# A change to a kernel

A Trainium2 kernel in raw Bass. Each change is traced through the code before it is run; then its result is given, and at the end why.

## The inputs

The reference program's inputs, by name, type and shape:

~~~text
L0_attn_a_hidden_states: float32 [2, 512, 256]
L0_attn_a_x_proj_w: float32 [48, 256]
L0_attn_a_dt_proj_w: float32 [256, 16]
L0_attn_a_dt_proj_b: float32 [256]
L0_attn_a_A_log: float32 [256, 16]
L0_attn_a_D: float32 [256]
L0_attn_b_gamma: float32 [256]
L0_attn_b_Wq: float32 [256, 2048]
L0_attn_b_Wkv: float32 [256, 256]
L0_attn_b_Wo: float32 [2048, 256]
L0_ffn_gate_w: float32 [16, 256]
L0_ffn_Wg: float32 [16, 256, 128]
L0_ffn_Wu: float32 [16, 256, 128]
L0_ffn_Wd: float32 [16, 128, 256]
L0_ffn_sWg: float32 [256, 256]
L0_ffn_sWu: float32 [256, 256]
L0_ffn_sWd: float32 [256, 256]
L1_attn_a_Wq: float32 [2048, 256]
L1_attn_a_Wk: float32 [512, 256]
L1_attn_a_Wv: float32 [512, 256]
L1_attn_a_Wo: float32 [256, 2048]
L1_attn_b_wq: float32 [256, 2048]
L1_attn_b_wk: float32 [256, 2048]
L1_attn_b_wv: float32 [256, 2048]
L1_attn_b_wo: float32 [2048, 256]
L1_ffn_gate_w: float32 [64, 256]
L1_ffn_w_gate: float32 [64, 256, 176]
L1_ffn_w_up: float32 [64, 256, 176]
L1_ffn_w_down: float32 [64, 176, 256]
L1_ffn_sw_gate: float32 [256, 352]
L1_ffn_sw_up: float32 [256, 352]
L1_ffn_sw_down: float32 [352, 256]
~~~

## The kernel

This version passes the check below. Parts that the changes do not touch are left out, as marked.

~~~python
from contextlib import ExitStack
import concourse.bass as bass
from concourse import mybir
F32 = mybir.dt.float32
BF16 = mybir.dt.bfloat16
F32R = mybir.dt.float32r
ALU = mybir.AluOpType
ACT = mybir.ActivationFunctionType
AX = mybir.AxisListType
P = 128
T, H = 1024, 256
SEQ = 512
NSEQ = T // SEQ
NT, NC = T // P, H // P
EPS = 1e-5
HEADS = 16
# ... lines 17 to 30 left out
        self.sem = nc.alloc_semaphore(f"{name}_{nc.next_id()}")
# ... lines 32 to 36 left out
def wait(eng, count, n, i=0, per=0):
    if isinstance(i, int):
        n += i * per
        if n > 0:
            eng.wait_ge(count.sem, n + count.prime)
    else:
        assert n + count.prime > 0, (count.sem, n)
        eng.wait_ge(count.sem, i * per + (n + count.prime))
# ... lines 45 to 47 left out
class Norm:
# ... lines 49 to 51 left out
        self.stats, self.moments, self.rooted, self.over, self.normed, self.turned = (
            Count(nc, n) for n in ("stats", "moments", "rooted", "over", "normed", "turned"))
# ... lines 54 to 64 left out
    def vector(self, dve):
        g, half = self.g, NT // 2
        for r in range(self.rounds):
            src = g.xn if r else g.x
            for h in range(2):
                if r:
                    dve.wait_ge(self.normed.sem, NT + half * (h - 1))
                for t in range(h * half, (h + 1) * half):
                    dve.bn_stats(g.bn[:, t, :], src[:, t, :]).then_inc(self.stats.sem, 1)
# ... lines 74 to 76 left out
            for h in range(2):
# ... lines 78 to 81 left out
                dve.wait_ge(self.moments.sem, NT * r + (h + 1) * half)
                for t in range(h * half, (h + 1) * half):
                    dve.tensor_scalar(g.xn[:, t, :], src[:, t, :], g.mv[:, t, 0:1], g.rstd[:, t:t + 1],
                                      ALU.subtract, ALU.mult).then_inc(self.normed.sem, 1)
# ... lines 86 to 93 left out
    def keep(self, eng, s, c):
        src, dst = self.turn[:, c, s * SEQ:(s + 1) * SEQ], self.g.xt[:, c, s * SEQ:(s + 1) * SEQ]
        gamma = None if self.gamma is None else self.gamma[:, c:c + 1]
        eng.wait_ge(self.turned.sem, (s * NC + c + 1) * (NT // 2))
# ... lines 98 to 103 left out
    def scalar(self, act):
        g, half = self.g, NT // 2
        for r in range(self.rounds):
            for h in range(2):
                cut = slice(h * half, (h + 1) * half)
                act.wait_ge(self.moments.sem, NT * r + (h + 1) * half)
# ... lines 110 to 113 left out
        for s in range(NSEQ):
            for c in range(NC):
                if s == 0:
                    self.keep(act, 0, c)
                if self.split:
                    act.wait_ge(self.kept[s].sem, c + 1)
                    cut = slice(s * SEQ, (s + 1) * SEQ)
                    act.activation(g.xh[:, c, cut], g.xt[:, c, cut], ACT.Copy).then_inc(self.high.sem, 1)
    def tensor(self, pe):
        g, half = self.g, NT // 2
        for s in range(NSEQ):
            for c in range(NC):
                for t in range(s * half, (s + 1) * half):
                    pe.wait_ge(self.normed.sem, NT * (self.rounds - 1) + t + 1)
                    pe.transpose(self.turn[:, c, t * P:(t + 1) * P], g.xn[:, t, c * P:(c + 1) * P],
                                 g.ident[:, :]).then_inc(self.turned.sem, 1)
def selective_scan(nc, g, d):
# ... lines 131 to 158 left out
    ):
        norm = Norm(nc, g, wide)
# ... lines 161 to 163 left out
        def _(sp):
            sp.dma_start(xw[:, :, :], d["xw"]).then_inc(c["loaded"].sem, 16)
            sp.dma_start(dtw[:, :], d["dtw"]).then_inc(c["loaded"].sem, 16)
            sp.dma_start(vecs[:, :], d["vecs"]).then_inc(c["loaded"].sem, 16)
            sp.dma_start(pick1[:, :], d["pick"]).then_inc(c["loaded"].sem, 16)
        @block.gpsimd
        def _(pool):
            pool.wait_ge(c["loaded"].sem, 64)
            pool.tensor_copy(pick[:, :, :], pick1[:, :].unsqueeze(2).broadcast_to([3 * HALF, HALF, P])) \
                .then_inc(c["selected"].sem, 1)
            for dc in range(NC):
                pool.wait_ge(c["relu"].sem, dc + 1)
                pool.wait_ge(c["lg"].sem, dc + 1)
                pool.tensor_tensor(relu[:, dc, :], relu[:, dc, :], lg[:, dc, :], ALU.add).then_inc(c["main"].sem, 1)
# ... lines 178 to 187 left out
        def _(pe):
            norm.tensor(pe)
            norm.wait_xt(pe)
            pe.wait_ge(c["loaded"].sem, 64)
# ... lines 192 to 235 left out
            for t in range(NT):
# ... lines 237 to 241 left out
                last.then_inc(c["turned"].sem, 1)
        @block.scalar
        def _(act):
            norm.scalar(act)
            for s in range(NSEQ):
                act.wait_ge(c["projected"].sem, s + 1)
                act.activation(rows[:, s * SEQ:(s + 1) * SEQ], acc[0:XROWS, 0, s * SEQ:(s + 1) * SEQ],
                               ACT.Copy).then_inc(c["rows"].sem, 1)
            act.wait_ge(c["loaded"].sem, 64)
# ... lines 251 to 266 left out
            act.wait_ge(c["ready"].sem, NC)
            act.sem_inc(c["copied"].sem, c["copied"].prime)
            with act.Fori(0, N_STATE // 2) as i:
                for k in range(2):
# ... lines 271 to 274 left out
                    for which, to in enumerate((bs, cs)):
# ... lines 276 to 280 left out
                        act.activation(to[:, k, :], wide[:, which, :], ACT.Copy).then_inc(c["copied"].sem, 1)
        @block.vector
        def _(dve):
            norm.vector(dve)
            norm.wait_xt(dve)
# ... lines 286 to 305 left out
            for dc in range(NC):
# ... lines 307 to 310 left out
                dve.tensor_tensor(du[:, dc, :], delta[:, dc, :], g.xt[:, dc, :], ALU.mult).then_inc(c["ready"].sem, 1)
            dve.wait_ge(c["ready"].sem, NC)
            dve.sem_inc(c["state"].sem, c["state"].prime)
            with dve.Fori(0, N_STATE // 2) as i:
                for k in range(2):
# ... lines 316 to 323 left out
                    for dc in range(NC):
                        wait(dve, c["driven"], 2 * k + dc + 1, i, 4)
                        wait(dve, c["read"], 2 * k + dc - 3, i, 4)
                        dve.tensor_tensor_scan(state[:, k, dc, :], decay[:, k, dc, :], drive[:, k, dc, :], 0.0,
                                               ALU.mult, ALU.add).then_inc(c["state"].sem, 1)
            for dc in range(NC):
                wait(dve, c["summed"], 2 * N_STATE - NC + dc + 1)
                wait(dve, c["read"], 2 * N_STATE)
                for s in range(NSEQ):
                    cut = slice(s * SEQ, (s + 1) * SEQ)
                    dve.scalar_tensor_tensor(state[:, 0, dc, cut], g.xt[:, dc, cut], dvec[:, dc:dc + 1],
                                             acc[:, dc, cut], ALU.mult, ALU.add).then_inc(c["gated"].sem, 1)
            for t in range(0, NT, 2):
                dve.wait_ge(c["turned"].sem, t + 2)
                x2 = g.x[:, t:t + 2, :].rearrange("p a h -> p (a h)")
                dve.tensor_tensor(x2, x2, wide[:, t // 4, (t % 4) * H:(t % 4 + 2) * H], ALU.add)
    finish(nc, [*c.values(), *norm.counts])
def mixture(nc, g, d):
# ... lines 342 to 348 left out
    with (
# ... lines 350 to 353 left out
        sbuf(nc, "wd", [P, 2, H], F32) as wd,
        sbuf(nc, "wd_hi", [P, 2, H], F32R) as wd_hi,
        sbuf(nc, "wd_lo", [P, 2, H], F32R) as wd_lo,
# ... lines 357 to 367 left out
        psum(nc, "outs", [P, NT, H], F32) as outs,
        nc.Block() as block,
    ):
        norm = Norm(nc, g, outs[:, :, :].rearrange("p (c a) h -> p c (a h)", c=NC), split=True)
        @block.sync
        def _(sp):
            sp.dma_start(router[:, :, :], d["router0"]).then_inc(c["loaded"].sem, 16)
            with sp.Fori(0, NU0 // 2) as i:
                for k in range(2):
                    src = d["w0"][bass.ds(2 * i + k, 1)].rearrange("o p n -> p (o n)")
                    wait(sp, c["gu_low"], k - 1, i, 2)
                    sp.dma_start(gu[:, k, :], src[:, 0:GU]).then_inc(gu_full[k].sem, 16)
                    wait(sp, c["d_low"], k - 1, i, 2)
                    sp.dma_start(wd[:, k, :], src[:, GU:]).then_inc(d_full[k].sem, 16)
        @block.tensor
        def _(pe):
            pe.sem_inc(c["down"].sem, c["down"].prime)
            pe.sem_inc(c["inner"].sem, c["inner"].prime)
            norm.tensor(pe)
            pe.wait_ge(c["loaded"].sem, 16)
            norm.wait_xt(pe)
# ... lines 389 to 393 left out
            def gate_up(i, n):
                k = n % 2
                wait(pe, c["gu_low"], n + 1, i, 2)
                for s in range(NSEQ):
                    if isinstance(i, int) and i == n == 0:
                        norm.wait_parts(pe, s)
                    wait(pe, c["prod"], 2 * n - 1 + s, i, 4)
                    cut = slice(s * SEQ, (s + 1) * SEQ)
                    for which, to in enumerate((gate, up)):
                        for kc in range(NC):
                            col = slice((which * NC + kc) * FF0, (which * NC + kc + 1) * FF0)
                            pe.matmul(to[:, s, :], gu_hi[:, k, col], g.xh[:, kc, cut], start=(kc == 0), stop=False)
                            pe.matmul(to[:, s, :], gu_hi[:, k, col], g.xl[:, kc, cut], start=False, stop=False)
                            last = pe.matmul(to[:, s, :], gu_lo[:, k, col], g.xh[:, kc, cut],
                                             start=False, stop=(kc == NC - 1))
                    last.then_inc(c["inner"].sem, 1)
            def down(i, n):
                k = n % 2
                wait(pe, c["d_low"], n + 1, i, 2)
                for t in range(NT):
# ... lines 414 to 417 left out
                    cut = slice(t * P, (t + 1) * P)
# ... lines 419 to 433 left out
        def _(act):
            for n in ("silu", "high", "gu_high", "d_high"):
                act.sem_inc(c[n].sem, c[n].prime)
            def split_gu(i, n):
                wait(act, gu_full[n % 2], 16 * (n // 2) + 16, i, 16)
                wait(act, c["inner"], 2 * n - 2, i, 4)
                act.activation(gu_hi[:, n % 2, :], gu[:, n % 2, :], ACT.Copy).then_inc(c["gu_high"].sem, 1)
            def split_d(i, n):
                wait(act, d_full[n % 2], 16 * (n // 2) + 16, i, 16)
                wait(act, c["down"], 2 * n - 2, i, 4)
                act.activation(wd_hi[:, n % 2, :], wd[:, n % 2, :], ACT.Copy).then_inc(c["d_high"].sem, 1)
            def inner_values(i, n):
# ... lines 446 to 449 left out
                for s in range(NSEQ):
                    wait(act, c["prod"], 2 * n + s + 1, i, 4)
                    wait(act, c["down"], 2 * n - 3 + s, i, 4)
                    act.activation(inner_hi[:, n % 2, s * SEQ:(s + 1) * SEQ], inner[:, s, :], ACT.Copy) \
                        .then_inc(c["high"].sem, 1)
            norm.scalar(act)
# ... lines 456 to 470 left out
        def _(pool):
            pool.sem_inc(c["gu_low"].sem, c["gu_low"].prime)
            pool.sem_inc(c["d_low"].sem, c["d_low"].prime)
            def split_gu(i, n):
                wait(pool, c["gu_high"], n + 1, i, 2)
                pool.tensor_tensor(gu_lo[:, n % 2, :], gu[:, n % 2, :], gu_hi[:, n % 2, :].bitcast(F32),
                                   ALU.subtract).then_inc(c["gu_low"].sem, 1)
            def split_d(i, n):
                wait(pool, c["d_high"], n + 1, i, 2)
                pool.tensor_tensor(wd_lo[:, n % 2, :], wd[:, n % 2, :], wd_hi[:, n % 2, :].bitcast(F32),
                                   ALU.subtract).then_inc(c["d_low"].sem, 1)
# ... lines 482 to 490 left out
        def _(dve):
            for n in ("prod", "low", "added"):
                dve.sem_inc(c[n].sem, c[n].prime)
            norm.vector(dve)
# ... lines 495 to 500 left out
            def inner_low(i, n, s):
                wait(dve, c["high"], 2 * n + s + 1, i, 4)
                cut = slice(s * SEQ, (s + 1) * SEQ)
                dve.tensor_tensor(inner_lo[:, n % 2, cut], inner[:, s, :], inner_hi[:, n % 2, cut].bitcast(F32),
                                  ALU.subtract).then_inc(c["low"].sem, 1)
            def add(i, n, half):
                for t in range(4 * half, 4 * half + 4):
# ... lines 508 to 512 left out
                    last = dve.scalar_tensor_tensor(g.x[:, t, :], outs[:, t, :], weight[:, t, e],
                                                    g.x[:, t, :], ALU.mult, ALU.add)
# ... lines 515 to 533 left out
            link(dve.tensor_scalar(total[:, :], total[:, :], 1e-6, None, ALU.add))
# ... lines 535 to 541 left out
            with dve.Fori(0, LAST) as i:
                for n in range(2):
# ... lines 544 to 546 left out
                    add(i, n, 0)
                    add(i, n, 1)
# ... lines 549 to 551 left out
            for n in range(2):
                add(LAST, n, 0)
                add(LAST, n, 1)
    finish(nc, [*c.values(), *norm.counts])
def attention(nc, g, d, name, kv_every, window, gamma=None, again=False):
    UNITS = HEADS * NSEQ
    U = 4 if kv_every == 4 else 2
    BODY = U * NSEQ
    LOOPS = HEADS // U - 1
    KVSLOTS = 2 if kv_every == 1 else 1
    NQ = SEQ // P
    groups = [[0, 1], [2, 3]] if window else [[0, 1], [2], [3]]
    NG = len(groups)
# ... lines 565 to 573 left out
    WIDTH = sum(width)
    def has_kv(m):
        return (m // NSEQ) % kv_every == 0
    def before(m, kind):
        if m < 0 and kv_every < HEADS:
            return before(m + BODY, kind) - before(BODY, kind)
        if m < 0:
            return m + NSEQ if kind == "rope" else NSEQ
        kv = sum(has_kv(j) for j in range(m))
        return kv if kind == "v" else m + kv
# ... lines 584 to 600 stand in the diff
        wq_lo = sb("wq_lo", [P, 2, NC, P], F32R)
        wk_hi = sb("wk_hi", [P, KVSLOTS, NC, P], F32R)
        wk_lo = sb("wk_lo", [P, KVSLOTS, NC, P], F32R)
        ropes = sb("ropes", [P, 2, 2, SEQ], F32)
        mask1 = sb("mask1", [P, 2, P], F32)
        mask = sb("mask", [P, 2, P], BF16)
        q = sb("q", [P, NSEQ, SEQ], F32)
        k = sb("k", [P, NSEQ, SEQ], F32)
        v = sb("v", [P, NSEQ, NQ, P], F32)
        swap = sb("swap", [P, 2, SEQ], F32)
        cosed = sb("cosed", [P, 2, SEQ], F32)
        prob = sb("prob", [P, NSEQ, WIDTH], F32)
        pt = sb("pt", [P, NSEQ, NQ, SEQ], F32)
        peak = sb("peak", [P, NSEQ, NQ], F32)
        sums = sb("sums", [P, NSEQ, NQ], F32)
        recip = sb("recip", [P, NSEQ, NQ], F32)
        o = sb("o", [P, HEADS, T], F32)
        banks = ctx.enter_context(psum(nc, "banks", [P, 8, SEQ], F32))
# ... lines 619 to 624 stand in the diff
        o_bank = banks[:, 7, :]
        v_bank = banks[:, 2, :] if VBANK else o_bank
        mover = ["v", "a"] if window else ["v", "v", "a"]
        def turned_by(n, gi):
            own = [j for j in range(NG) if mover[j] == mover[gi]]
            return c["pt_" + mover[gi]], n * len(own) + own.index(gi) + 1, BODY * len(own)
        @block.sync
        def _(sp):
            sp.dma_start(ropes[:, 0], d["rope_q"]).then_inc(c["loaded"].sem, 16)
            sp.dma_start(ropes[:, 1], d["rope_k"]).then_inc(c["loaded"].sem, 16)
            sp.dma_start(mask1[:, :, :], d["mask"].rearrange("p (a n) -> p a n", a=2)).then_inc(c["loaded"].sem, 16)
            def load(i, h):
                at = bass.ds(i * U + h, 1) if not isinstance(i, int) else slice(i * U + h, i * U + h + 1)
                wait(sp, c["wq_low"], h - 1, i, U)
                sp.dma_start(wq[:, h % 2], d[name + "_q"][at].rearrange("o p c n -> p (o c) n")) \
                    .then_inc(wq_full[h % 2].sem, 16)
                if has_kv(NSEQ * h) and kv_every < HEADS:
                    kvh = h // kv_every
                    at = bass.ds(i * (U // kv_every) + kvh, 1)
                    wait(sp, c["vproj"], NSEQ * (kvh + 1 - KVSLOTS), i, per_v)
                    sp.dma_start(wkv[:, kvh % KVSLOTS].rearrange("p a c n -> p (a c) n"),
                                 d[name + "_kv"][at].rearrange("o p a c n -> p (o a c) n")) \
                        .then_inc(kv_full[kvh % KVSLOTS].sem, 16)
            if kv_every == HEADS:
                sp.dma_start(wkv[:, 0].rearrange("p a c n -> p (a c) n"),
                             d[name + "_kv"][0:1].rearrange("o p a c n -> p (o a c) n")).then_inc(kv_full[0].sem, 16)
# ... lines 651 to 657 stand in the diff
                pe.sem_inc(c[n].sem, c[n].prime)
            norm.tensor(pe)
            norm.wait_parts(pe)
            pe.wait_ge(c["ready"].sem, 1)
            def rope_unit(i, m, which):
                s = m % NSEQ
                r = before(m, "rope") + which
                wait(pe, c["cosed"], r - 1, i, per_rope)
                if which == 0:
                    h = m // NSEQ
                    wait(pe, c["wq_low"], h + 1, i, U)
                    hi, lo = wq_hi[:, h % 2], wq_lo[:, h % 2]
                else:
                    kvh = m // NSEQ // kv_every
                    wait(pe, c["wk_low"], kvh + 1, i, U // kv_every)
                    hi, lo = wk_hi[:, kvh % KVSLOTS], wk_lo[:, kvh % KVSLOTS]
                cut = slice(s * SEQ, (s + 1) * SEQ)
                for kc in range(NC):
                    pe.matmul(p_bank[r % 2], hi[:, kc, :], g.xh[:, kc, cut], start=(kc == 0), stop=False)
                    pe.matmul(p_bank[r % 2], hi[:, kc, :], g.xl[:, kc, cut], start=False, stop=False)
                    last = pe.matmul(p_bank[r % 2], lo[:, kc, :], g.xh[:, kc, cut], start=False, stop=(kc == NC - 1))
                last.then_inc(c["proj"].sem, 1)
            def value_unit(i, m):
# ... lines 681 to 683 left out
                wait(pe, c["vkept"], before(m, "v"), i, per_v)
                if not VBANK:
                    wait(pe, c["okept"], m - 1, i, BODY)
# ... lines 687 to 692 left out
            def score(i, m, gi):
                s = m % NSEQ
                if gi == 0:
                    r = before(m + 1, "rope") if m >= 0 else 0
                    wait(pe, c["rotated"], r, i, per_rope)
                wait(pe, c["expd"], NG * (m - 1) + gi + 1, i, NG * BODY)
                for t in groups[gi]:
# ... lines 700 to 702 left out
                    lo = 0 if window and len(keys[t]) == 2 else 1
                    last = pe.matmul(out[:, (len(keys[t]) - 2 + lo) * P:], g.identb[:, :],
                                     mask[:, lo:, :].rearrange("p a n -> p (a n)"), start=False, stop=True)
                last.then_inc(c["scores"].sem, 1)
            def turn(i, n, gi):
# ... lines 708 to 718 left out
                last.then_inc(c["turned"].sem, 1)
            def sum_values(i, n):
# ... lines 721 to 724 left out
                wait(pe, c["okept"], n, i, BODY)
                wait(pe, c["vkept"], before(n + 1, "v"), i, per_v)
                if not VBANK:
                    m = min(n + 2, UNITS - i * BODY) if isinstance(i, int) else n + 2
                    wait(pe, c["vkept"], before(m, "v"), i, per_v)
                order = [0, 2, 1, 3] if window else list(range(NQ))
                for j, x in enumerate(order):
                    to = min(x + 2, NQ) * P if window else SEQ
                    last = pe.matmul(o_bank[:, x * P:to], v[:, s, x, :], pt[:, s, x, x * P:to],
                                     start=(j == 0), stop=(j == NQ - 1))
                last.then_inc(c["values"].sem, 1)
            def slot(i, n):
                static = isinstance(i, int)
                live = lambda m: not static or 0 <= i * BODY + m < UNITS
                kv = lambda m: has_kv(m) and (kv_every < HEADS or static and i * BODY + m < NSEQ)
# ... lines 740 to 746 left out
                    if kv(n + 3):
                        rope_unit(i, n + 3, 1)
                if live(n):
                    sum_values(i, n)
                if live(n + 2) and kv(n + 2):
                    value_unit(i, n + 2)
            for n in range(-3, 0):
                slot(0, n)
            with pe.Fori(0, LOOPS) as i:
                for n in range(BODY):
# ... lines 757 to 769 stand in the diff
            wait(eng, c["values"], n - 1, i, BODY)
            at = 0
            for t in groups[gi]:
                m = len(keys[t])
                src = t_bank[(NG * n + gi) % 2][:, at:at + m * P].rearrange("p (k q) -> p k q", q=P)
                dst = pt[:, s, keys[t][0]:keys[t][-1] + 1, t * P:(t + 1) * P]
                if mover[gi] == "v":
                    last = eng.tensor_copy(dst, src)
                else:
                    last = eng.activation(dst, src, ACT.Copy)
# ... lines 780 to 782 left out
        def _(act):
            for n in ("swapped", "expd", "pt_a", "okept", "vkept", "wq_high", "wk_high"):
                act.sem_inc(c[n].sem, c[n].prime)
            def weights_high(i, m):
                h = m // NSEQ
                wait(act, wq_full[h % 2], 16 * (h // 2) + 16, i, 16 * U // 2)
                wait(act, c["proj"], before(m - 3, "rope") + 1, i, per_rope)
                act.activation(wq_hi[:, h % 2], wq[:, h % 2], ACT.Copy).then_inc(c["wq_high"].sem, 1)
                if has_kv(m) and (kv_every < HEADS or m == 0):
                    kvh = h // kv_every
                    wait(act, kv_full[kvh % KVSLOTS], 16 * (kvh // KVSLOTS) + 16, i, 16 * (U // kv_every) // KVSLOTS)
                    wait(act, c["proj"], before((kvh - KVSLOTS) * kv_every * NSEQ + 1, "rope") + 2, i, per_rope)
                    act.activation(wk_hi[:, kvh % KVSLOTS], wkv[:, kvh % KVSLOTS, 0], ACT.Copy) \
                        .then_inc(c["wk_high"].sem, 1)
            def swap_halves(i, m, which):
                r = before(m, "rope") + which
                wait(act, c["proj"], r + 1, i, per_rope)
                wait(act, c["rotated"], r - 1, i, per_rope)
                act.activation(swap[0:P // 2, r % 2, :], p_bank[r % 2][P // 2:P, :], ACT.Copy)
                act.activation(swap[P // 2:P, r % 2, :], p_bank[r % 2][0:P // 2, :], ACT.Copy) \
                    .then_inc(c["swapped"].sem, 1)
            def exps(i, m, gi):
                s = m % NSEQ
                wait(act, c["peak"], NG * m + gi + 1, i, NG * BODY)
                wait(act, c["turned"], NG * (m - 2) + gi + 1, i, NG * BODY)
# ... lines 808 to 812 left out
            def slot(i, n):
                static = isinstance(i, int)
                live = lambda m: not static or 0 <= i * BODY + m < UNITS
                kv = lambda m: has_kv(m) and (kv_every < HEADS or static and i * BODY + m < NSEQ)
# ... lines 817 to 827 left out
                if live(n):
                    wait(act, c["values"], n + 1, i, BODY)
                    h = n // NSEQ
                    s = n % NSEQ
                    at = bass.ds(i * U + h, 1) if not static else slice(i * U + h, i * U + h + 1)
                    act.activation(o[:, at, s * SEQ:(s + 1) * SEQ].rearrange("p a n -> p (a n)"), o_bank,
                                   ACT.Copy).then_inc(c["okept"].sem, 1)
                if live(n + 2) and kv(n + 2):
                    m = n + 2
                    wait(act, c["vproj"], before(m, "v") + 1, i, per_v)
                    wait(act, c["values"], m - 1, i, BODY)
# ... lines 839 to 844 stand in the diff
            with act.Fori(0, LOOPS) as i:
                for n in range(BODY):
# ... lines 847 to 852 stand in the diff
            dve.wait_ge(c["loaded"].sem, 48)
            dve.tensor_scalar(mask[:, :, :], mask1[:, :, :], NEG, None, ALU.mult) \
                .then_inc(c["ready"].sem, 1)
            for n in ("cosed", "sined", "pt_v"):
                dve.sem_inc(c[n].sem, c[n].prime)
            def peaks(i, m, gi):
                s = m % NSEQ
                wait(dve, c["scores"], NG * m + gi + 1, i, NG * BODY)
                wait(dve, c["expd"], NG * (m - 2) + gi + 1, i, NG * BODY)
                for t in groups[gi]:
# ... lines 863 to 866 left out
            def recips(i, m, gi):
                s = m % NSEQ
                wait(dve, c["expd"], NG * m + gi + 1, i, NG * BODY)
                cut = slice(groups[gi][0], groups[gi][-1] + 1)
                dve.reciprocal(recip[:, s, cut], sums[:, s, cut]).then_inc(c["recip"].sem, 1)
            def rotate(i, m, which):
                r = before(m, "rope") + which
                wait(dve, c["swapped"], r + 1, i, per_rope)
                wait(dve, c["rotated"], r - 1, i, per_rope)
# ... lines 876 to 879 left out
            def slot(i, n):
                static = isinstance(i, int)
                live = lambda m: not static or 0 <= i * BODY + m < UNITS
                kv = lambda m: has_kv(m) and (kv_every < HEADS or static and i * BODY + m < NSEQ)
# ... lines 884 to 890 left out
                if live(n + 1):
                    recips(i, n + 1, NG - 1)
                if live(n + 3):
                    rotate(i, n + 3, 0)
                    if kv(n + 3):
                        rotate(i, n + 3, 1)
            for n in range(-3, 0):
                slot(0, n)
            with dve.Fori(0, LOOPS) as i:
                for n in range(BODY):
# ... lines 901 to 910 stand in the diff
                pool.sem_inc(c[n].sem, c[n].prime)
            def weights_low(i, m):
                h = m // NSEQ
                wait(pool, c["wq_high"], h + 1, i, U)
                pool.tensor_tensor(wq_lo[:, h % 2], wq[:, h % 2], wq_hi[:, h % 2].bitcast(F32), ALU.subtract) \
                    .then_inc(c["wq_low"].sem, 1)
                if has_kv(m) and (kv_every < HEADS or m == 0):
                    kvh = h // kv_every
                    k = kvh % KVSLOTS
                    wait(pool, c["wk_high"], kvh + 1, i, U // kv_every)
                    pool.tensor_tensor(wk_lo[:, k], wkv[:, k, 0], wk_hi[:, k].bitcast(F32), ALU.subtract) \
                        .then_inc(c["wk_low"].sem, 1)
            def norms(i, m, gi):
                s = m % NSEQ
                wait(pool, c["recip"], NG * m + gi + 1, i, NG * BODY)
                pool.sem_inc(c["turns"].sem, 1)
                for t in groups[gi]:
                    part = prob[:, s, cols[t]:cols[t] + len(keys[t]) * P]
                    last = pool.tensor_scalar(part, part, recip[:, s, t:t + 1], None, ALU.mult)
                last.then_inc(c["normed"].sem, 1)
            def rotated(i, m, which):
                s = m % NSEQ
                r = before(m, "rope") + which
                wait(pool, c["sined"], r + 1, i, per_rope)
                wait(pool, c["cosed"], r + 1, i, per_rope)
                wait(pool, c["scores"], NG * (m - 1), i, NG * BODY)
                pool.tensor_tensor((k if which else q)[:, s, :], cosed[:, r % 2, :], swap[:, r % 2, :], ALU.add) \
                    .then_inc(c["rotated"].sem, 1)
            def slot(i, n):
                static = isinstance(i, int)
                live = lambda m: not static or 0 <= i * BODY + m < UNITS
                kv = lambda m: has_kv(m) and (kv_every < HEADS or static and i * BODY + m < NSEQ)
# ... lines 943 to 954 left out
            with pool.Fori(0, LOOPS) as i:
                for n in range(BODY):
                    slot(i, n)
            for n in range(BODY):
                slot(LOOPS, n)
    finish(nc, [*c.values(), *norm.counts])
def capacity_mixture(nc, g, d):
    c = {n: Count(nc, n, p) for n, p in (
        ("loaded", 0), ("own_v", 0), ("logits", 0), ("shared_w", 0), ("peak", 0), ("expd", 0), ("masked", 0),
# ... lines 964 to 967 left out
        ("kept0", 4), ("kept1", 4), ("inner", 4), ("silu", 4), ("acted", 4), ("turned", 4), ("moved", 4),
# ... lines 969 to 971 left out
    BODY = 2
    LOOPS = NG1 // BODY - 1
    with ExitStack() as ctx:
        def sb(name, shape, dtype):
            return ctx.enter_context(sbuf(nc, name, shape, dtype))
# ... lines 977 to 992 left out
        xrest = sb("xrest", [P, NT, H], F32)
        xparts = sb("xparts", [P, 3, NT, H], BF16)
        shgu, shgu_hi, shgu_lo = (sb("shgu", [P, 2, NC, NSH * P], dt) for dt in (F32, F32R, F32R))
        shd, shd_hi, shd_lo = (sb("shd", [P, NSH, H], dt) for dt in (F32, F32R, F32R))
# ... lines 997 to 1001 left out
        wd = sb("wd", [HF1, 2, GE, 2, H], F32)
# ... lines 1003 to 1010 left out
        y = sb("y", [P, H], F32)
        yparts = sb("yparts", [P, 2, 2, H], F32R)
        acc = ctx.enter_context(psum(nc, "acc", [P, NT, H], F32))
        banks = ctx.enter_context(psum(nc, "banks", [P, 4, SEQ], F32))
        block = ctx.enter_context(nc.Block())
        b_gather, b_weight = banks[:, 0, 0:NC * P], banks[:, 0, NC * P:NC * P + GE * 3]
        b_spread, b_inner = banks[:, 1, :], banks[:, 2, 0:2 * FF1]
        b_turn, b_out = banks[0:HF1, 3, 0:2 * P], banks[:, 3, H:2 * H]
        norm = Norm(nc, g, banks[:, :, :].rearrange("p (c s) n -> p c (s n)", c=NC), split=True)
# ... lines 1020 to 1022 left out
        def _(sp):
            for to, name in ((router[:, :, :], "router1"), (ranks1[:, :], "before"), (slot1[:, :], "slot1"),
                             (own[:, :], "own")):
                sp.dma_start(to, d[name]).then_inc(c["loaded"].sem, 16)
            sp.dma_start(shgu[:, :, :, :], d["shared1_gu"].rearrange("p a c n -> p a c n")).then_inc(c["shared_w"].sem, 16)
            sp.dma_start(shd[:, :, :], d["shared1_d"]).then_inc(c["shared_w"].sem, 16)
            with sp.Fori(0, NG1 // BODY) as i:
                for k in range(BODY):
                    at = bass.ds(BODY * i + k, 1)
                    wait(sp, c["inner"], k - 1, i, BODY)
                    sp.dma_start(wgu[:, k], d["w1_gu"][at].rearrange("o p e c n -> p (o e) c n")) \
                        .then_inc(gu_full[k].sem, 16)
                    wait(sp, c["down"], k - 1, i, BODY)
                    sp.dma_start(wd[:, k], d["w1_d"][at].rearrange("o p e c n -> p (o e) c n")) \
# ... lines 1037 to 1040 left out
        def _(pe):
            for n in ("inner", "down", "gathered", "spread0", "spread1", "turned", "summed"):
                pe.sem_inc(c[n].sem, c[n].prime)
            norm.tensor(pe)
            norm.wait_xt(pe)
            pe.wait_ge(c["loaded"].sem, 64)
            for t in range(NT):
                for kc in range(NC):
                    last = pe.matmul(banks[:, 0, t * NE1:(t + 1) * NE1], g.xt[:, kc, t * P:(t + 1) * P],
                                     router[:, kc, :], start=(kc == 0), stop=(kc == NC - 1))
            last.then_inc(c["logits"].sem, 1)
            def count_places():
                pe.wait_ge(c["masked"].sem, 1)
                for t in range(NT):
                    pe.matmul(banks[:, 1, t * NE1:(t + 1) * NE1], ranks[:, 0:P], maskb[:, t, :], start=True, stop=False)
                    last = pe.matmul(banks[:, 1, t * NE1:(t + 1) * NE1], ranks[:, P:], prior[:, t, :],
                                     start=False, stop=True)
                last.then_inc(c["places"].sem, 1)
            norm.wait_parts(pe)
            pe.wait_ge(c["sw_low"].sem, 1)
            for j in range(NSH):
                for s in range(NSEQ):
# ... lines 1063 to 1066 left out
                    cut, col = slice(s * SEQ, (s + 1) * SEQ), slice(j * P, (j + 1) * P)
                    for which in range(2):
                        to = b_sh[:, (n % 2) * 2 + which, :]
                        for kc in range(NC):
                            hi, lo = shgu_hi[:, which, kc, col], shgu_lo[:, which, kc, col]
                            pe.matmul(to, hi, g.xh[:, kc, cut], start=(kc == 0), stop=False)
                            pe.matmul(to, hi, g.xl[:, kc, cut], start=False, stop=False)
                            last = pe.matmul(to, lo, g.xh[:, kc, cut], start=False, stop=(kc == NC - 1))
# ... lines 1075 to 1077 left out
            for t in range(NT):
                if t % (NT // NSEQ) == 0:
                    wait(pe, c["slow"], (NSH - 1) * NSEQ + t // (NT // NSEQ) + 1)
                cut = slice(t * P, (t + 1) * P)
# ... lines 1082 to 1089 left out
            def gather(i, m):
# ... lines 1091 to 1094 left out
                for hc in range(NC):
                    for t in range(NT):
                        for part in range(3):
                            pe.matmul(b_gather[:, hc * P:(hc + 1) * P], xparts[:, part, t, hc * P:(hc + 1) * P],
                                      pick[:, k, t, :], start=(t == 0 and part == 0),
                                      stop=(t == NT - 1 and part == 2))
                at = bass.ds(BODY * i + m, 1) if not isinstance(i, int) else slice(BODY * i + m, BODY * i + m + 1)
# ... lines 1102 to 1105 left out
            def spread(i, m, half):
                k = m % 2
                wait(pe, c["kept1" if half == 0 else "kept0"], m + half, i, BODY)
                for j in range(4):
                    t = 4 * half + j
                    last = pe.matmul(b_spread[:, j * P:(j + 1) * P], pick[:, k, t, :], g.identb[:, :],
                                     start=True, stop=True)
                last.then_inc(c[f"spread{half}"].sem, 1)
# ... lines 1114 to 1124 left out
            def turn(i, n):
# ... lines 1126 to 1129 left out
                last.then_inc(c["turned"].sem, 1)
# ... lines 1131 to 1140 left out
            def sum_up(i, n):
# ... lines 1142 to 1145 left out
                for t in range(NT):
                    for part in range(2):
# ... lines 1148 to 1174 left out
        def _(act):
# ... lines 1176 to 1183 left out
            for n in range(NSH * NSEQ + 1):
# ... lines 1185 to 1188 left out
                if n < 3:
                    wait(act, c["xrest"], n)
                    src = xrest if n else g.xn
                    act.activation(xparts[:, n], src[:, :, :], ACT.Copy).then_inc(c["xpart"].sem, 1)
# ... lines 1193 to 1197 left out
            def slot(i, n):
# ... lines 1199 to 1204 left out
                if live(i, n):
# ... lines 1206 to 1208 left out
                    wait(act, c["turned"], n + 1, i, BODY)
# ... lines 1210 to 1212 left out
                if live(i, n + 1):
# ... lines 1214 to 1216 left out
                    act.activation(pickt[:, m % 2, SEQ:T], b_spread, ACT.Copy).then_inc(c["kept1"].sem, 1)
# ... lines 1218 to 1226 left out
        def _(pool):
            pool.wait_ge(c["shared_w"].sem, 32)
            for n, (w, hi, lo) in enumerate(((shgu, shgu_hi, shgu_lo), (shd, shd_hi, shd_lo))):
                w, hi, lo = (a[tuple([slice(None)] * len(a.shape))] for a in (w, hi, lo))
                pool.tensor_copy(hi, w).then_inc(c["sw_high"].sem, 1)
                pool.wait_ge(c["sw_high"].sem, n + 1)
                pool.tensor_tensor(lo, w, hi.bitcast(F32), ALU.subtract).then_inc(c["sw_low"].sem, 1)
            for n in range(NSH * NSEQ):
# ... lines 1235 to 1237 left out
                pool.tensor_tensor(shin_lo[:, j, cut], shinner[:, n % 2, :], shin_hi[:, j, cut].bitcast(F32),
                                   ALU.subtract).then_inc(c["slow"].sem, 1)
        @block.vector
        def _(dve):
# ... lines 1242 to 1249 left out
            norm.wait_xn(dve)
            dve.memset(score[:, :, NE1:], SENTINEL)
            dve.memset(prior[:, 0, :], 0.0)
            dve.wait_ge(c["loaded"].sem, 64)
# ... lines 1254 to 1281 left out
            def rest(part):
                src = xrest if part else g.xn
                dve.wait_ge(c["xpart"].sem, part + 1)
                dve.tensor_tensor(xrest[:, :, :], src[:, :, :], xparts[:, part], ALU.subtract).then_inc(c["xrest"].sem, 1)
# ... lines 1286 to 1315 left out
            def slot(i, n):
# ... lines 1317 to 1324 left out
                if live(i, n):
                    wait(dve, c["silu"], n + 1, i, BODY)
                    wait(dve, c["turned"], n, i, BODY)
# ... lines 1328 to 1357 left out
            for t in range(0, NT, 2):
                x2 = g.x[:, t:t + 2, :].rearrange("p a h -> p (a h)")
# ... lines 1360 to 1363 left out
def hybrid_layers_kernel(nc, ins, out):
# ... lines 1365 to 1367 left out
        nc.sbuf_tensor("xn", [P, NT, H], F32) as g.xn,
        nc.sbuf_tensor("xt", [P, NC, T], F32) as g.xt,
        nc.sbuf_tensor("xh", [P, NC, T], F32R) as g.xh,
        nc.sbuf_tensor("xl", [P, NC, T], F32R) as g.xl,
# ... lines 1372 to 1381 left out
    ):
        loaded, = counts = [Count(nc, "loaded")]
        with nc.Block() as block:
            @block.sync
            def _(sp):
                sp.dma_start(g.x[:, :, :], ins["x"]).then_inc(loaded.sem, 16)
                sp.dma_start(g.ident[:, :], ins["ident"]).then_inc(loaded.sem, 16)
                sp.dma_start(g.gamma[:, :], ins["gamma"]).then_inc(loaded.sem, 16)
                sp.wait_ge(loaded.sem, 48)
            @block.vector
            def _(dve):
# ... lines 1393 to 1395 left out
                dve.wait_ge(loaded.sem, 48)
# ... lines 1397 to 1400 left out
        with nc.Block() as block:
            @block.sync
            def _(sp):
                sp.dma_start(out, g.x[:, :, :]).then_inc(stored.sem, 16)
                sp.wait_ge(stored.sem, 16)
# ... lines 1406 to 1414 left out
def kernel(**inputs):
# ... lines 1416 to 1450 left out
    rope = np.stack([np.concatenate([cos, cos]), np.concatenate([-sin, sin])], 1)
# ... lines 1452 to 1464 left out
    for n, (wq, wk, wv, wo) in weights.items():
# ... lines 1466 to 1491 left out
~~~

## The check

Each version is built for the chip and then run in the instruction-level simulator with its race detector on. The run must end, and the outputs must be finite and agree with the reference within bounds. A version can fail by a data race, a semaphore race, a deadlock, NaN or inf, wrong values, a read of memory that it has not written, or a refusal by the build. The simulator fills memory that was never written with NaN and refuses most reads of bytes that still belong to an earlier tile.

## Change 1, to the kernel above

~~~diff
--- before.py
+++ after.py
@@ -584,17 +584,19 @@
     per_rope = BODY if kv_every == HEADS else before(BODY, "rope")
     per_v = 0 if kv_every == HEADS else before(BODY, "v")
     c = {n: Count(nc, n, p) for n, p in (
-        ("loaded", 0), ("wo", 0), ("wq_even", 0), ("wq_odd", 0), ("kv_even", 0), ("kv_odd", 0), ("ready", 0), ("turns", 0),
+        ("loaded", 0), ("wo_first", 0), ("wo_second", 0), ("wo_high", 0), ("wo_low", 0), ("o_high", 0), ("o_low", 0),
+        ("o_used", 0), ("wq_even", 0), ("wq_odd", 0), ("kv_even", 0), ("kv_odd", 0), ("ready", 0), ("turns", 0),
         ("wq_high", 2), ("wq_low", 2), ("wk_high", 2), ("wk_low", 2),
         ("proj", 8), ("swapped", 4), ("cosed", 6), ("sined", 4), ("rotated", 6),
         ("vproj", 4), ("vkept", 4), ("scores", 8), ("peak", 0), ("expd", 8), ("recip", 0), ("normed", 0),
-        ("turned", 8), ("pt_v", 8), ("pt_a", 8), ("values", 6), ("okept", 4), ("out", 0))}
+        ("turned", 8), ("pt_v", 8), ("pt_a", 8), ("values", 6), ("okept", 4))}
     wq_full, kv_full = (c["wq_even"], c["wq_odd"]), (c["kv_even"], c["kv_odd"])
     VBANK = window
     with ExitStack() as ctx:
         def sb(name, shape, dtype):
             return ctx.enter_context(sbuf(nc, name, shape, dtype))
-        wo = sb("wo", [P, HEADS, H], F32)
+        wo_hi = sb("wo_hi", [P, HEADS, H], F32R)
+        wo_lo = sb("wo_lo", [P, HEADS, H], F32R)
         wq = sb("wq", [P, 2, NC, P], F32)
         wkv = sb("wkv", [P, KVSLOTS, 2, NC, P], F32)
         wq_hi = sb("wq_hi", [P, 2, NC, P], F32R)
@@ -619,6 +621,9 @@
         block = ctx.enter_context(nc.Block())
         norm = Norm(nc, g, banks[:, 0:4, :].rearrange("p (c s) n -> p c (s n)", c=NC), gamma=gamma, again=again,
                     split=True)
+        wo = g.xn
+        WO = HEADS // 2
+        o_stage = [part[:, :, :].rearrange("p k (h n) -> p k h n", n=P) for part in (g.xh, g.xl)]
         s_bank = [banks[:, j, :] for j in range(NG)]
         t_bank = [banks[:, 3 + j, :] for j in range(2)]
         p_bank = [banks[:, 5 + j, :] for j in range(2)]
@@ -651,7 +656,6 @@
             with sp.Fori(0, HEADS // U) as i:
                 for h in range(U):
                     load(i, h)
-            sp.dma_start(wo[:, :, :], d[name + "_o"]).then_inc(c["wo"].sem, 16)
         @block.tensor
         def _(pe):
             for n in ("proj", "vproj", "scores", "turned", "values"):
@@ -757,13 +761,24 @@
                     slot(i, n)
             for n in range(BODY):
                 slot(LOOPS, n)
-            pe.wait_ge(c["wo"].sem, 16)
-            wait(pe, c["okept"], UNITS)
-            for t in range(NT):
-                for h in range(HEADS):
-                    last = pe.matmul(banks[:, t // 2, (t % 2) * H:(t % 2 + 1) * H], o[:, h, t * P:(t + 1) * P],
-                                     wo[:, h, :], start=(h == 0), stop=(h == HEADS - 1))
-                last.then_inc(c["out"].sem, 1)
+            for u in range(2 * NT):
+                t, half = u // 2, u % 2
+                wait(pe, c["wo_low"], 2 * (half + 1))
+                wait(pe, c["o_low"], u + 1)
+                to = banks[:, t // 2, (t % 2) * H:(t % 2 + 1) * H]
+                for h in range(WO):
+                    o_hi, o_lo = (part[:, half, h, :] for part in o_stage)
+                    hi, lo = (w[:, half * WO + h, :] for w in (wo_hi, wo_lo))
+                    pe.matmul(to, o_hi, hi, start=(half == h == 0), stop=False)
+                    pe.matmul(to, o_hi, lo, start=False, stop=False)
+                    last = pe.matmul(to, o_lo, hi, start=False, stop=(half == 1 and h == WO - 1))
+                last.then_inc(c["o_used"].sem, 1)
+        def o_half(u):
+            return o[:, (u % 2) * WO:(u % 2 + 1) * WO, u // 2 * P:(u // 2 + 1) * P]
+        def wo_piece(p):
+            n = HEADS // 4
+            return slice(p * n, (p + 1) * n), slice(p % 2 * n, (p % 2 + 1) * n)
+        pieces = {BODY - 4: [0], BODY - 3: [1], BODY - 1: [2, 3]}
         def move_turned(eng, i, n, gi):
             s = n % NSEQ
             wait(eng, c["turned"], NG * n + gi + 1, i, NG * BODY)
@@ -839,6 +854,8 @@
                     act.activation(v[:, m % NSEQ].rearrange("p t n -> p (t n)"), v_bank, ACT.Copy) \
                         .then_inc(c["vkept"].sem, 1)
             norm.scalar(act)
+            act.wait_ge(norm.turned.sem, NC * NT)
+            act.dma_start(wo[:, :, :], d[name + "_o"][:, 0:WO, :]).then_inc(c["wo_first"].sem, 16)
             weights_high(0, 0)
             for n in range(-3, 0):
                 slot(0, n)
@@ -847,6 +864,18 @@
                     slot(i, n)
             for n in range(BODY):
                 slot(LOOPS, n)
+                if n == BODY - 2:
+                    wait(act, c["wo_low"], 2)
+                    act.dma_start(wo[:, :, :], d[name + "_o"][:, WO:, :]).then_inc(c["wo_second"].sem, 16)
+                for p in pieces.get(n, []):
+                    act.wait_ge(c["wo_first" if p < 2 else "wo_second"].sem, 16)
+                    to, src = wo_piece(p)
+                    act.activation(wo_hi[:, to, :], wo[:, src, :], ACT.Copy).then_inc(c["wo_high"].sem, 1)
+            wait(act, c["okept"], UNITS)
+            wait(act, c["proj"], before(BODY, "rope") + LOOPS * per_rope)
+            for u in range(2 * NT):
+                wait(act, c["o_used"], u - 1)
+                act.activation(o_stage[0][:, u % 2], o_half(u), ACT.Copy).then_inc(c["o_high"].sem, 1)
         @block.vector
         def _(dve):
             norm.vector(dve)
@@ -901,10 +930,22 @@
                     slot(i, n)
             for n in range(BODY):
                 slot(LOOPS, n)
-            for t in range(0, NT, 2):
-                dve.wait_ge(c["out"].sem, t + 2)
-                x2 = g.x[:, t:t + 2, :].rearrange("p a h -> p (a h)")
-                dve.tensor_tensor(x2, x2, banks[:, t // 2, :], ALU.add)
+                for p in pieces.get(n, []):
+                    wait(dve, c["wo_high"], p + 1)
+                    to, src = wo_piece(p)
+                    dve.tensor_tensor(wo_lo[:, to, :], wo[:, src, :], wo_hi[:, to, :].bitcast(F32), ALU.subtract) \
+                        .then_inc(c["wo_low"].sem, 1)
+            def add_out(pair):
+                dve.wait_ge(c["o_used"].sem, 4 * (pair + 1))
+                x2 = g.x[:, 2 * pair:2 * pair + 2, :].rearrange("p a h -> p (a h)")
+                dve.tensor_tensor(x2, x2, banks[:, pair, :], ALU.add)
+            for u in range(2 * NT):
+                wait(dve, c["o_high"], u + 1)
+                dve.tensor_tensor(o_stage[1][:, u % 2], o_half(u), o_stage[0][:, u % 2].bitcast(F32), ALU.subtract) \
+                    .then_inc(c["o_low"].sem, 1)
+                if u >= 5 and u % 4 == 1:
+                    add_out(u // 4 - 1)
+            add_out(NT // 2 - 1)
         @block.gpsimd
         def _(pool):
             for n in ("rotated", "wq_low", "wk_low"):
~~~

### Trace

1. The hunks, in the diff's order.
   - Counters: drops `wo` and `out`; adds `wo_first`, `wo_second`, `wo_high`, `wo_low`, `o_high`, `o_low`, `o_used`, all with prime 0.
   - SBUF: the F32 `wo` becomes `wo_hi` and `wo_lo`, both F32R.
   - Aliases: `wo = g.xn`; `o_stage` views `g.xh` and `g.xl` as [P, 2, 8, 128].
   - Sync: the `wo` load is removed.
   - PE: the output projection becomes 16 units of 24 F32R matmuls into banks 0 to 3.
   - Helpers: `o_half`, `wo_piece`, `pieces`.
   - Act: two loads into `wo`, four rounding copies, sixteen `o` rounding copies.
   - DVE: four `wo_lo` subtractions, sixteen `o_low` subtractions, and `add_out`.

2. Does the space still fit? Bytes per partition, worst case KVSLOTS = 2 without a window.
   - `wo_hi` + `wo_lo` come to 32768. `wq`, `wq_hi` and `wq_lo` come to 6144, `wkv` to 4096, `wk_hi` + `wk_lo` to 4096: 47104 so far.
   - `ropes` 8192, `mask1` 1024, `mask` 512, and `q`, `k`, `v`, `swap`, `cosed` 20480: 77312.
   - `prob` with WIDTH 128+256+384+512 = 1280 takes 10240 and `pt` 16384; the three small ones take 96; `o` takes 65536: 169568.
   - `x`, `xn`, `xt`, `xh`, `xl` add 40960: 210528.
   - The Trainium skill's SBUF page gives about 208 KiB usable, 212992 bytes. That leaves about 2,300 for `ident` (512), `identb` (about 256), `gamma`, `bn`, `mv` and `rstd`, a few hundred more, and whatever else the left-out lines declare. Some of those declarations are left out. The sum fits, narrowly; a window or KVSLOTS = 1 makes it smaller.

3. Who still uses `g.xn` when the first load lands? `act.wait_ge(norm.turned.sem, NC * NT)` waits for 16. `Norm.tensor` issues 2·2·4 = 16 transposes, each adding one, so 16 means every transpose has read `xn`. Each waited for `normed` up to NT·(rounds−1)+t+1, so the last DVE write precedes the load, and so does any second-round `bn_stats` read. The load is [P, 8, 256] into [P, NT, H] = [P, 8, 256]. Nothing printed in attention reads `xn` afterwards. Act may issue HWDGE loads.

4. Are the pieces ordered? `wo_piece(0)` gives rows 0:4 from 0:4, p=1 gives 4:8 from 4:8, p=2 gives 8:12 from 0:4, p=3 gives 12:16 from 4:8. Act waits `wo_first` at 16, copies, and adds `wo_high`. DVE waits `wo_high` p+1, subtracts, and adds `wo_low`. The second load waits `wo_low` 2, which follows DVE's reads of pieces 0 and 1, and those follow Act's copies. The reuse of `wo` is closed; pieces 2 and 3 wait `wo_second` at 16, one load on each semaphore.

5. Can the interleaving lock? With BODY 8 the keys are 4, 5, 7; with BODY 4 they are 0, 1, 3. After slot BODY−4, DVE waits for piece 0 from Act, issued after Act's slot BODY−4. That Act slot needs `values` n+1, hence PE's `sum_values(n)` and DVE's moves for n. Printed DVE work in slot n reaches forward (`recips` n+1, `rotate` n+3), so no printed Act wait in slot n needs DVE's slot n+1. After slot BODY−2 Act waits `wo_low` 2; DVE gives that after its slot BODY−3, needing only Act work already issued. The middles of the `slot` bodies are left out; the printed lines show no cycle.

6. Are `xh` and `xl` free when `o_stage` overwrites them? Act waits `okept` at UNITS and `proj` at before(BODY)+LOOPS·per_rope. For kv_every < HEADS that is (LOOPS+1)·per_rope, every rope unit. For kv_every = 16, BODY is 4, before(4) = 4+2 = 6, LOOPS = 7 and per_rope = 4: 34 = 32 query units + 2 key units. Value projections precede the last `sum_values` on PE, and the TensorE page states that matmuls complete in program order; Act waited for that `values` before `okept`. So all readers of both buffers are finished. DVE's first write to `xl` waits `o_high` 1, behind those same waits.

7. The two-slot rotation, with numbers.
   - u=0: Act waits `o_used` −1, skipped by `if n > 0`. u=1: 0, skipped. u=2: waits 1, so unit 0's matmuls have read slot 0. u=15: waits 14, so unit 13 has left slot 1.
   - PE waited `o_low` u+1 before those matmuls, so DVE's read of `o_stage[0]` for that unit has also ended. DVE's write to `o_stage[1]` inherits `o_used` u−1 through `o_high`.
   - `o_half(5)` is heads 8:16 and tokens 256:384, matching PE's t=2, half=1. `o` itself is covered by the wait on `okept`.

8. Accumulation and banks. `start=(half == h == 0)` is true only at half 0, h 0; stop at half 1, h 7. Unit pair t=0 ends before t=1 starts in the other half of bank 0, so clearing the bank's written-bits harms no open group. DVE's `add_out(0)` waits `o_used` 4, when units 0 to 3 are complete and PE has moved to bank 1. Calls come at u=5, 9, 13 with waits 4, 8, 12, then 16 at the end. At u=5, `o_low` 6 is already issued, so PE is not held by DVE's wait.

9. Old tenants of banks 0 to 3. PE lost its `wait(pe, c["okept"], UNITS)`, but `o_low` 1 follows `o_high` 1, which follows Act's `okept` wait. Scores were read by peaks and exps before the last values, and turned banks were moved before `sum_values`; `v_bank` was copied by then. The removed wait is replaced by that chain.

10. Operands. Act Copy to F32R and DVE subtraction of an F32 bitcast match legal forms: SBUF sources, partition start 0 for both. `add_out` has one PSUM input. PE gets F32R on both sides, K=128, 256 output columns, 1 KiB in one bank. `wo_hi` and `wo_lo` are fully written before PE's waits for 2 and 4. The product hi·hi + hi·lo + lo·hi keeps near-F32 accuracy, and the indices match the old `o[:, h]` with `wo[:, h]`.

11. Weighing. No ordering or value fault was found. The riskiest new access is the overwrite of `g.xh`/`g.xl`, closed by the `proj` total together with `okept` at UNITS. What remains open is the narrow SBUF total and the left-out slot lines. The forecast is that the version passes.

Verdict before the run: it passes the check (chance of passing: 82 in 100).

### Result

The version passed the check.

## Why change 1 passed

A near version deadlocked:

~~~text
DeadlockException: Deadlock detected!
simulate(): machine quiescent with 14 timeline(s) still parked — deadlock:
  Core 0: ACT waits for DVE, DVE waits for ACT.
  The program has branches, so an instruction said to be still to come may never run.
  Core 0: ACT is stuck at I-2916 (DMACopy, kernel.py:869): wo_low_1587 (Sem104) is 1 and must be >= 2. DVE I-3331 (TensorTensor, kernel.py:936) would add 1, but DVE is stuck at it; 2 more instructions would add to it.
[cut]
~~~

From that version to this one:

~~~diff
--- before.py
+++ after.py
@@ -865,5 +865,5 @@
             for n in range(BODY):
                 slot(LOOPS, n)
-                if n == BODY - 3:
+                if n == BODY - 2:
                     wait(act, c["wo_low"], 2)
                     act.dma_start(wo[:, :, :], d[name + "_o"][:, WO:, :]).then_inc(c["wo_second"].sem, 16)
~~~

Act runs one queue, and its second load into `wo` waits for `wo_low` at 2. That count needs DVE to subtract piece 1, which waits `wait(dve, c["wo_high"], p + 1)`, that is 2, and Act itself supplies the second `wo_high`. So Act must issue the copy of piece 1 before it waits. The deciding rule comes from the code: an engine must not wait for a count that depends on its own later instruction.

`pieces` puts piece 1 at `BODY - 3`, and within a trip the load test stands before the piece loop. With `if n == BODY - 2:` the copy for piece 1 was issued one trip earlier, and no piece belongs to `BODY - 2`. Pieces 2 and 3 come at `BODY - 1`, after the load is issued.

The near version tested `BODY - 3`, so Act reached the wait in the same trip but ahead of that copy. Its message fits: `wo_low_1587` is 1, ACT is stuck at DMACopy I-2916, and DVE is stuck at TensorTensor I-3331. Likely I-3331 is piece 1's subtraction waiting for `wo_high` 2, since the message prints no `wo_high` value. The two further instructions that would add are pieces 2 and 3.

The trace in hindsight. The forecast was right. Step 5 decided it: after slot `BODY−2` Act waits `wo_low` 2, and DVE supplies it "needing only Act work already issued". That is exactly what the near version broke; step 4 had the increments in order.

The recount agrees: 210528 bytes in step 2, 34 rope units in step 6, waits of 4, 8, 12 and 16 in step 8.

Step 2 takes WIDTH 1280 and the small tensors from left-out lines, and step 5 leaves the middles of the `slot` bodies open. The result settles both doubts for the build and the simulated run: the tensors fit, and no cycle appeared. A run on a chip was not run.

To carry over. When a buffer's reload is placed among pipelined pieces on the same engine, check that every piece whose completion the reload waits for is issued on that engine before the wait, including the statement order inside the same loop trip.
